# A change to a kernel

A Trainium2 kernel in raw Bass. Each change is traced through the code before it is run; then its result is given, and at the end why.

## The inputs

From the reference program:

~~~python
kernel_name = 'mk_xattn_ffn_d1_seqx_r4_7472c3'
~~~

The reference program's inputs, by name, type and shape:

~~~text
x: float32 [64, 128, 512]
ctx_2048: float32 [64, 128, 512]
L0_xattn_Wq: float32 [512, 2048]
L0_xattn_Wk: float32 [512, 512]
L0_xattn_Wv: float32 [512, 512]
L0_xattn_Wo: float32 [2048, 512]
L0_xattn_q_norm_w: float32 [128]
L0_xattn_k_norm_w: float32 [128]
L0_ffn_gate_w: float32 [12, 512]
L0_ffn_w1: float32 [12, 64, 512]
L0_ffn_w2: float32 [12, 512, 64]
L0_ffn_w3: float32 [12, 64, 512]
~~~

## The kernel

This version passes the check below. Parts that the changes do not touch are left out, as marked.

~~~python
from contextlib import ExitStack
import numpy as np
import concourse.bass as bass
from concourse import mybir
from concourse.alu_op_type import AluOpType as ALU
NB, SEQ, HID = 64, 128, 512
NH, NG, HD = 16, 4, 128
HPG = NH // NG
NC = HID // 128
NU = NB * NG
T = NB * SEQ
E, F = 12, 64
CAP = -(-T * 5 // (4 * E))
NT = -(-CAP // 128)
assert CAP % NT == 0
CP = NT * 128
STRIDE = 2 * CP
LIST1 = E * STRIDE
ROWS = LIST1 + E * CP
BIG = 1 << 20
# ... lines 21 to 27 stand in the diff
    with ExitStack() as ctx:
        def sb(name, shape, dt=f32):
# ... lines 30 to 41 stand in the diff
        d_join = [sem("d_joined_even"), sem("d_joined_odd")]
        d_join0 = [sem("d_joined_0"), sem("d_joined_1")]
        d_w13 = [sem(f"d_w13_{i}") for i in range(2)]
# ... lines 45 to 60 stand in the diff
        CNT = [(NT + 1) // 2, NT // 2]
        PAIRS = E // 2
        def join(eng, e):
            n = eng.value_load(first_n[0:1, e:e + 1], min_val=0, max_val=CAP)
            eng.dma_start(table_d[bass.ds(n + e * STRIDE, CP), :],
                          table_d[LIST1 + e * CP:LIST1 + (e + 1) * CP, :]).then_inc(
                              d_join0[e] if e < 2 else d_join[e % 2], 16)
        @block.sync
        def _(sp):
# ... lines 70 to 76 stand in the diff
                sp.dma_start(from_i[i][0:FULL, :, :], entries(j, i)).then_inc(d_from[i], 16)
            def load_to(j, i):
# ... lines 79 to 90 stand in the diff
            for i in range(2):
                load_w13(0, i)
                load_w2(0, i)
            sp.wait_ge(s_n, 1)
            join(sp, 0)
            join(sp, 2)
            sp.wait_ge(s_z, 4)
            sp.wait_ge(d_join0[0], 16)
            load_from(0, 0)
            join(sp, 4)
            sp.wait_ge(d_join0[1], 16)
            load_from(0, 1)
            for e in range(6, E, 2):
                join(sp, e)
            for i in range(2):
# ... lines 106 to 112 stand in the diff
            with sp.Fori(0, PAIRS - 2) as j:
                for i in range(2):
                    ahead_3(j, i)
                    ahead_2(j, i)
            ahead_3(PAIRS - 2, 0)
            ahead_2(PAIRS - 2, 0)
            ahead_2(PAIRS - 2, 1)
        @block.gpsimd
        def _(pool):
            def gather(j, i):
                wait_apart(pool, (d_from[i], 16 * j + 16), (xg_used[i], j))
                for t in range(NT):
# ... lines 125 to 131 stand in the diff
                for t in range(NT):
                    wait_apart(pool, (yev_done[t % 2], CNT[t % 2] * e + t // 2 + 1))
                    nc.gpsimd.indirect_dma_start(
                        out=out, out_offset=bass.IndirectOffsetOnAxis(ap=to_i[i][:, t, 0:1], axis=0),
                        in_=yb[i][:, t, :], in_offset=None, compute_op=ALU.add).then_inc(d_add[i], 16)
            for tile in from_i + to_i:
                nc.gpsimd.memset(tile[:, :, 1], 0)
                nc.gpsimd.iota(tile[:, :, 0], pattern=[[1, NT]], base=T, channel_multiplier=NT).then_inc(s_z, 1)
            for i in range(2):
                nc.gpsimd.memset(xg[i][:, :, :], 0.0).then_inc(s_z, 1)
            pool.wait_ge(s_z, 6)
            for e in range(3):
                gather(e // 2, e % 2)
            for e in range(2):
                gather((e + 3) // 2, (e + 3) % 2)
                scatter_add(0, e)
            with pool.Fori(1, PAIRS - 2) as j:
                for i in range(2):
                    gather(j + 1 + i, 1 - i)
                    scatter_add(j, i)
            gather(PAIRS - 1, 1)
            for e in range(E - 4, E):
                scatter_add(e // 2, e % 2)
            for i in range(2):
                pool.wait_ge(d_add[i], 16 * NT * PAIRS)
        @block.tensor
# ... lines 158 to 165 stand in the diff
                                                 xg[i][:, t, c * 128:(c + 1) * 128], ident[:, :])
                    tr.then_inc(tr_done, 1)
            def up(j, i):
                e = 2 * j + i
                pe.wait_ge(tr_done, NT * (e + 1))
                pe.sem_inc(xg_used[i], 1)
                pe.wait_ge(d_w13[i], 16 * (j + 1))
                for k, (lo, hi) in enumerate(HALF):
                    pe.wait_ge(ev_done, NT * e + hi // 128)
                    wait(pe, g_done, 2 * e)
                    for c in range(NC):
                        mm = nc.tensor.matmul(H_B[k][:, 0:hi - lo], w13_s[i][:, c, :], xgT[:, c, lo:hi],
                                              start=(c == 0), stop=(c == NC - 1))
# ... lines 179 to 186 stand in the diff
                        for q in range(2):
# ... lines 188 to 197 stand in the diff
                    up(j + i, 1 - i)
                down(j, i)
            nc.tensor.matmul(pb[0][:, 0:2 * E], ones_b[:, :], macc[:, :], start=True, stop=True).then_inc(s_tot, 1)
            transposes(0, 0)
            up(0, 0)
            step(0, 0)
            step(0, 1)
            with pe.Fori(1, PAIRS - 1) as j:
                step(j, 0)
                step(j, 1)
            step(PAIRS - 1, 0)
            step(PAIRS - 1, 1, more=False)
        def weigh_outputs(eng, scaled, p, j, i, between=None):
            e = 2 * j + i
            wait(eng, d_to[i], 16 * j + 16)
            wait(eng, d_add[i], 16 * NT * j)
            for n, t in enumerate(range(p, NT, 2)):
                eng.wait_ge(y_done[p], CNT[p] * e + n + 1)
                scaled(yb[i][:, t, :], Y_B[t % 3][:, :], to_i[i][:, t, 1:2].bitcast(f32)).then_inc(yev_done[p], 1)
                if between and n == 1:
# ... lines 218 to 224 stand in the diff
                    act.wait_ge(tr_done, NT * e + t + 1)
                    nc.scalar.copy(xgT[:, :, t * 128:(t + 1) * 128],
# ... lines 227 to 249 stand in the diff
                step(j, 0)
                step(j, 1)
            step(PAIRS - 1, 0)
            step(PAIRS - 1, 1, more=False)
        @block.vector
# ... lines 255 to 261 stand in the diff
                                            ALU.mult).then_inc(g_done, 1)
            def silu(j, i):
                e = 2 * j + i
# ... lines 265 to 274 stand in the diff
                weigh_outputs(dve, lambda o, x, w: nc.vector.tensor_scalar(o, x, w, None, ALU.mult), 1, j, i)
                if more:
                    silu(j + i, 1 - i)
            dve.wait_ge(s_tot, 1)
            nc.vector.tensor_scalar(tot[:, :], pb[0][:, 0:E], float(CAP), None, ALU.min).then_inc(s_min, 1)
            dve.wait_ge(s_min, 1)
            nc.vector.tensor_copy(first_n[:, :], tot[:, :]).then_inc(s_n, 1)
            products(0, 0)
            silu(0, 0)
            step(0, 0)
            step(0, 1)
            with dve.Fori(1, PAIRS - 1) as j:
                step(j, 0)
                step(j, 1)
            step(PAIRS - 1, 0)
            step(PAIRS - 1, 1, more=False)
def build(nc, x, xT, cT, wq, wk, wv, wo, qw, kw, gateT, w13, w2T, out):
    f32, f32r, bf16, i32, u32 = (mybir.dt.float32, mybir.dt.float32r, mybir.dt.bfloat16,
                                 mybir.dt.int32, mybir.dt.uint32)
    ACT = mybir.ActivationFunctionType
    AX = mybir.AxisListType
    xn2_d = nc.dram_tensor("xn2_scratch", (T, HID), f32, kind="Internal").ap()
    table_d = nc.dram_tensor("token_table", (ROWS, 2), i32, kind="Internal").ap()
    def wait(eng, sem, n, apart=False):
        if isinstance(n, int) and n <= 0:
            return
        if apart:
            wait_apart(eng, (sem, n))
        else:
            eng.wait_ge(sem, n)
    def wait_apart(eng, *pairs):
        with ExitStack() as regs:
            values = []
            for s, n in pairs:
                if not isinstance(n, int):
                    reg = regs.enter_context(eng.register(f"wait_{s.name}_{nc.next_id()}"))
                    eng.reg_add(reg, n, 0)
                    n = reg
                values.append((s, n))
            eng.wait_ge(s_const, 1)
            for s, n in values:
                if not (isinstance(n, int) and n <= 0):
                    eng.wait_ge(s, n)
    keep = ExitStack()
    with keep:
        def sem(name):
            return keep.enter_context(nc.semaphore(name))
        def psum(name):
            return keep.enter_context(nc.psum_tensor(name, [128, 512], f32))
        ident = keep.enter_context(nc.sbuf_tensor("ident", [128, 128], f32))
        ones_b = keep.enter_context(nc.sbuf_tensor("ones_b", [128, 128], bf16))
        macc = keep.enter_context(nc.sbuf_tensor("macc", [128, 2 * E], bf16))
        pb = [psum(f"pb{i}") for i in range(8)]
        s_table, s_const = sem("s_table_scattered"), sem("s_const")
        with ExitStack() as ctx:
            def sb(name, shape, dt=f32):
                return ctx.enter_context(nc.sbuf_tensor(name, shape, dt))
            wqp = [sb(f"wq_{p}", [128, NC, NH * HD], f32r) for p in ("hi", "lo")]
            wkvp = [sb(f"wkv_{p}", [128, 2, NC, NG * HD], f32r) for p in ("hi", "lo")]
            wop = [sb(f"wo_{p}", [128, NH, HID], f32r) for p in ("hi", "lo")]
            xp = [sb(f"x_{p}", [128, NC, 128], f32r) for p in ("hi", "lo")]
            cp = [sb(f"c_{p}", [128, NC, 128], f32r) for p in ("hi", "lo")]
            qp = [sb(f"q_{p}", [128, HPG, 128], f32r) for p in ("hi", "lo")]
            k_parts = sb("k_parts", [128, NG, 2, 128], f32r)
            kp = [k_parts[:, :, p, :] for p in range(2)]
            vp = [sb(f"v_{p}", [128, NG, HD], f32r) for p in ("hi", "lo")]
            ptp = [sb(f"pt_{p}", [128, HPG, 128], f32r) for p in ("hi", "lo")]
            otp = [sb(f"ot_{p}", [128, HPG, 128], f32r) for p in ("hi", "lo")]
            work = sb("work", [128, 8, 512])
            q_nat, probs, k_nat, xn2 = (work[:, i, :] for i in range(4))
            raw, x_stat, x_res = (work[:, i, :] for i in range(4, 7))
            junk = work[:, 7, :].rearrange("p (h t) -> p h t", h=4)
            xn2T = k_nat
            tri = sb("tri", [128, 128], bf16)
            gate = sb("gate", [128, NC, E])
            iota12 = sb("iota12", [128, E])
            mean_w = sb("mean_w", [128, 128])
            sentinel = sb("sentinel", [128, NT, 2], i32)
            small = sb("small", [128, 160])
            at = [0]
# ... lines 355 to 368 left out
            dst, tokf, entry = sm(2, i32), sm(1), sm(4, i32)
# ... lines 370 to 377 left out
            df_done, e10_done, den_done, w0_done, w1_done = (sem(n) for n in (
# ... lines 379 to 412 left out
            def lot_parts(l):
                kind, n = LOTS[l]
                cols = slice(n * 128, (n + 1) * 128)
                if kind in "kv":
                    return [w[:, "kv".index(kind), :, cols] for w in wkvp]
                if kind == "q":
                    return [w[:, :, cols] for w in wqp]
# ... lines 420 to 425 left out
            def _(sp):
# ... lines 427 to 450 left out
                for l, (kind, n) in enumerate(LOTS):
# ... lines 452 to 458 left out
                    cols = slice(n * 128, (n + 1) * 128)
                    src = (wo[cols, :] if kind == "o" else wq_v[:, :, cols] if kind == "q"
                           else wkv_v["kv".index(kind)][:, :, cols])
                    sp.dma_start(stage(l), src).then_inc(d_w[l % NST], 16)
                sp.wait_ge(s_const, 1)
                sp.dma_start(table_d[LIST1:, :].rearrange("(e p t) o -> p e (t o)", p=128, t=NT),
                             sentinel[:, :, :].rearrange("p t o -> p (t o)")[:, None, :].broadcast_to(
                                 [128, E, 2 * NT])).then_inc(d_sent, 16)
                sp.dma_start(out[T:T + CP, :], x.rearrange("b t n -> (b t) n")[0:CP, :]).then_inc(d_sent, 16)
# ... lines 468 to 482 left out
                with sp.Fori(2, NB - 1) as b:
                    body(b)
                body(NB - 1, last=True)
                store_x1(NB - 1)
                store_xn2(NB - 1)
                sp.wait_ge(d_x1, 16 * NB)
                sp.wait_ge(d_xn2, 16 * NB)
                sp.wait_ge(d_sent, 32)
            @block.tensor
            def _(pe):
# ... lines 493 to 571 left out
                def attend(b, g):
# ... lines 573 to 578 left out
                    for n, (a, b_) in enumerate(PARTS):
# ... lines 580 to 582 left out
                def out_project(b, g, h):
# ... lines 584 to 589 left out
                    for n, (a, b_) in enumerate(PARTS):
# ... lines 591 to 663 left out
                with pe.Fori(2, NB - 1) as b:
                    body(b)
                body(NB - 1, last=True)
                attend(NB - 1, NG - 1)
                for h in range(HPG):
                    out_project(NB - 1, NG - 1, h)
                transpose_x(NB - 1, last=True)
                route(NB - 1)
                positions(NB - 1, last=True)
            @block.scalar
            def _(act):
                raw_v = raw.rearrange("p (c t) -> p c t", c=NC)
                def split_c(b):
                    wait(act, d_c, 16 * (b + 1))
                    wait(act, v_done, b)
                    nc.scalar.copy(cp[0][:, :, :], raw_v).then_inc(c_hi, 1)
                def split_x(b):
                    wait(act, d_x, 16 * (b + 1))
                    wait(act, q_done, 4 * b)
                    nc.scalar.copy(xp[0][:, :, :], raw_v).then_inc(x_hi, 1)
                def copy_k(b):
# ... lines 685 to 687 left out
                    nc.scalar.copy(k_nat, Q_B[:, :]).then_inc(k_cp, 1)
# ... lines 689 to 695 left out
                def split_v(b):
                    wait(act, v_done, b + 1)
                    wait(act, ot_done, 4 * b)
                    nc.scalar.copy(vp[0][:, :, :], V_B[:, :].rearrange("p (g t) -> p g t", g=NG)).then_inc(v_hi, 1)
                def copy_q(b, g):
# ... lines 701 to 704 left out
                    nc.scalar.copy(q_nat, Q_B[:, :]).then_inc(q_cp, 1)
                def split_q(b, g):
# ... lines 707 to 709 left out
                    nc.scalar.copy(qp[0][:, :, :], QT_B[:, :].rearrange("p (h t) -> p h t", h=HPG)).then_inc(q_hi, 1)
                def copy_s2(b, g):
                    u = 4 * b + g
                    wait(act, pt_done, u)
                    for k, done in enumerate((sc_half, sc_done)):
                        wait(act, done, u + 1)
                        nc.scalar.copy(probs[:, 256 * k:256 * k + 256].rearrange("p (h t) -> p h t", h=2),
# ... lines 717 to 726 left out
                def split_p(b, g):
# ... lines 728 to 730 left out
                    nc.scalar.copy(ptp[0][:, :, :], PT_B[:, :].rearrange("p (h t) -> p h t", h=HPG)).then_inc(pt_hi, 1)
                def split_o(b, g):
# ... lines 733 to 735 left out
                    nc.scalar.copy(otp[0][:, :, :], OT_B[:, :].rearrange("p (h t) -> p h t", h=HPG)).then_inc(ot_hi, 1)
# ... lines 737 to 740 left out
                def copy_xt(b, keys_after=True):
# ... lines 742 to 744 left out
                    nc.scalar.copy(xn2T, V_B[:, :]).then_inc(xt_cp, 1)
                for l, (kind, n) in enumerate(LOTS):
# ... lines 747 to 750 left out
                    nc.scalar.copy(lot_parts(l)[0], stage(l)).then_inc(w_hi, 1)
# ... lines 752 to 788 left out
                with act.Fori(2, NB - 1) as b:
                    body(b)
                body(NB - 1, last=True)
                split_o(NB - 1, NG - 1)
                copy_xt(NB - 1, keys_after=False)
                exp_diff(NB - 1)
            @block.vector
            def _(dve):
                def minus(part, whole):
                    return nc.vector.tensor_tensor(part[1], whole, part[0].bitcast(f32), ALU.subtract)
                nc.vector.memset(mean_w[:, :], 1.0 / HID).then_inc(s_mw, 1)
# ... lines 800 to 804 left out
                nc.vector.tensor_tensor(wqk, qw_s, kw_s, ALU.mult).then_inc(wqk_done, 1)
# ... lines 806 to 823 left out
                def square_k(b):
# ... lines 825 to 827 left out
                    for g in range(NG):
                        kk = k_nat[:, g * 128:(g + 1) * 128]
                        sq = nc.vector.tensor_tensor_reduce(out=junk[:, g, :], in0=kk, in1=kk, scale=1.0, scalar=0.0,
                                                            op0=ALU.mult, op1=ALU.add, accum_out=k_ssq[:, g:g + 1])
                    sq.then_inc(k_sq, 1)
                def scale_k(b):
                    wait(dve, k_r, b + 1)
                    kv = k_nat.rearrange("p (g t) -> p g t", g=NG)
                    nc.vector.tensor_tensor(kv, kv, k_rms[:, :, None].broadcast_to([128, NG, 128]),
                                            ALU.mult).then_inc(k_sc, 1)
                def split_k(b):
                    wait(dve, k_hi, b + 1)
                    nc.vector.scalar_tensor_tensor(out=kp[1], in0=view(Q_B), scalar=wqk,
                                                   in1=kp[0].bitcast(f32), op0=ALU.mult,
                                                   op1=ALU.subtract).then_inc(k_lo, 1)
# ... lines 843 to 845 left out
                def square_q(b, g):
# ... lines 847 to 851 left out
                    for h in range(HPG):
                        qq = q_nat[:, h * 128:(h + 1) * 128]
                        sq = nc.vector.tensor_tensor_reduce(out=junk[:, h, :], in0=qq, in1=qq, scale=1.0, scalar=0.0,
                                                            op0=ALU.mult, op1=ALU.add, accum_out=q_ssq[:, h:h + 1])
# ... lines 856 to 859 left out
                def maxima(b, g):
# ... lines 861 to 874 left out
                    nc.vector.scalar_tensor_tensor(out=nmax, in0=smax, scalar=-1.0, in1=q_rms,
                                                   op0=ALU.mult, op1=ALU.mult).then_inc(nm_done, 1)
                def normalise(b, g):
# ... lines 878 to 880 left out
                    nc.vector.reciprocal(rsums, psums).then_inc(rs_done, 1)
                    wait(dve, rs_done, u + 1)
                    pv = probs.rearrange("p (h t) -> p h t", h=HPG)
                    nc.vector.tensor_tensor(pv, pv, rsums[:, :, None].broadcast_to([128, HPG, 128]),
                                            ALU.mult).then_inc(p_done, 1)
# ... lines 886 to 902 left out
                def norm2(b):
# ... lines 904 to 906 left out
                    nc.vector.tensor_scalar(xn2, x_res, mv_2[:, 0:1], rstd_2, ALU.subtract,
                                            ALU.mult).then_inc(xn2_done, 1)
# ... lines 909 to 911 left out
                def choose(b):
# ... lines 913 to 919 left out
                    nc.vector.tensor_tensor(diff, top8[:, 1:2], top8[:, 0:1], ALU.subtract).then_inc(df_done, 1)
# ... lines 921 to 926 left out
                def count(b):
                    wait(dve, pos_done, b + 1)
                    wait(dve, p2, b)
                    nc.vector.tensor_tensor(posm, OT_B[:, 0:2 * E], mask, ALU.mult).then_inc(pm, 1)
                    wait(dve, mac, b + 1)
                    nc.vector.tensor_tensor(macc[:, :], macc[:, :], mask, ALU.add).then_inc(mac, 1)
                def place(b):
                    wait(dve, e10_done, b + 1)
                    nc.vector.tensor_scalar(den, e10, 1.0, None, ALU.add).then_inc(den_done, 1)
                    wait(dve, pm, b + 1)
                    nc.vector.tensor_reduce(pos2, posm.rearrange("p (k e) -> p k e", k=2), AX.X,
                                            ALU.add).then_inc(p2, 1)
                    wait(dve, den_done, b + 1)
                    wait(dve, s_table, 32 * b)
                    nc.vector.reciprocal(entry_t[:, 0, 1:2].bitcast(f32), den).then_inc(w0_done, 1)
                    wait(dve, p2, b + 1)
                    nc.vector.tensor_scalar(over, pos2, float(CAP), float(BIG), ALU.is_ge, ALU.mult).then_inc(ov, 1)
                    wait(dve, w0_done, b + 1)
                    nc.vector.tensor_tensor(entry_t[:, 1, 1:2].bitcast(f32), entry_t[:, 0, 1:2].bitcast(f32), e10,
                                            ALU.mult).then_inc(w1_done, 1)
                    wait(dve, ov, b + 1)
                    nc.vector.tensor_tensor(over, over, pos2, ALU.add).then_inc(ovb, 1)
                    wait(dve, tok_n, b)
                    nc.vector.tensor_copy(entry_t[:, :, 0], tokf.broadcast_to([128, 2])).then_inc(tok_i, 1)
                    wait(dve, ovb, b + 1)
                    nc.vector.scalar_tensor_tensor(out=over[:, 0:1], in0=idxf[:, 0:1], scalar=float(STRIDE),
                                                   in1=over[:, 0:1], op0=ALU.mult, op1=ALU.add)
                    nc.vector.scalar_tensor_tensor(out=over[:, 1:2], in0=idxf[:, 1:2], scalar=float(CP),
                                                   in1=over[:, 1:2], op0=ALU.mult, op1=ALU.add).then_inc(d0, 1)
                    wait(dve, tok_i, b + 1)
                    nc.vector.tensor_scalar(tokf, tokf, 128.0, None, ALU.add).then_inc(tok_n, 1)
                    wait(dve, d0, b + 1)
                    nc.vector.tensor_tensor(dst, over, list_off, ALU.add).then_inc(dst_rdy, 1)
                for l in range(NLOT):
                    if l + 1 < NLOT and LOTS[l + 1][0] == "q":
                        n, part = LOTS[l + 1][1], stage(l + 1)
                        dve.wait_ge(w_mean, n + 1)
                        nc.vector.tensor_tensor(part, part, mean_cols(n)[:, None, :].broadcast_to([128, NC, 128]),
                                                ALU.subtract).then_inc(w_cent, 1)
                    dve.wait_ge(w_hi, l + 1)
                    hi, lo = lot_parts(l)
                    nc.vector.tensor_tensor(lo, stage(l), hi.bitcast(f32), ALU.subtract).then_inc(w_lo, 1)
                    if l == V_IN - 1:
                        split_c(0)
                    if l == Q_IN + 2 * NG - 1:
                        split_x(0)
                        stats_x(0)
                dve.wait_ge(s_const, 1)
                dve.wait_ge(w_lo, NLOT)
                square_k(0)
                square_q(0, 0)
                scale_k(0)
                split_k(0)
                split_q(0, 0)
                def body(b, first=False, last=False):
                    early = isinstance(b, int) and b < 2
                    for g in range(NG):
                        prev = (b, g - 1) if g else (b - 1, NG - 1)
                        nxt = (b, g + 1) if g < NG - 1 else (b + 1, 0)
                        if g == 3 and not first:
                            copy_logits(b - 1)
                        maxima(b, g)
                        if not (first and g == 0):
                            split_o(*prev)
                        if g == 1 and not first:
                            residual(b - 1)
                        if g == 2 and not first:
                            norm2(b - 1)
                        if g == 3 and not early:
                            place(b - 2)
                        if g == 3 and not first:
                            choose(b - 1)
                        normalise(b, g)
                        if g == 3 and not last:
                            split_x(b + 1)
                            square_k(b + 1)
                            stats_x(b + 1)
                            scale_k(b + 1)
                        if not (last and g == NG - 1):
                            square_q(*nxt)
                        if g == 0:
                            split_v(b)
                        if g == 3 and not last:
                            split_k(b + 1)
                        if not (last and g == NG - 1):
                            split_q(*nxt)
                        split_p(b, g)
                        if g == 0 and not last:
                            split_c(b + 1)
                        if g == 1 and not first:
                            stats_2(b - 1)
                        if g == 3 and not first:
                            count(b - 1)
                body(0, first=True)
                body(1)
# ... lines 1022 to 1033 stand in the diff
            @block.gpsimd
            def _(pool):
                nc.gpsimd.memset(ident[:, :], 0.0)
                nc.gpsimd.memset(ones_b[:, :], 1.0)
                nc.gpsimd.memset(tri[:, :], 1.0)
                nc.gpsimd.iota(iota12[:, :], pattern=[[1, E]], base=0, channel_multiplier=0,
                               allow_small_or_imprecise_dtypes=True)
                nc.gpsimd.iota(tokf, pattern=[[0, 1]], base=0, channel_multiplier=1,
                               allow_small_or_imprecise_dtypes=True)
                nc.gpsimd.memset(sentinel[:, :, 1], 0)
                nc.gpsimd.iota(sentinel[:, :, 0], pattern=[[1, NT]], base=T,
                               channel_multiplier=NT).then_inc(s_zero, 1)
                pool.wait_ge(s_zero, 1)
                nc.gpsimd.affine_select(out=ident[:, :], in_=ident[:, :], compare_op=ALU.not_equal, fill=1.0,
                                        base=0, pattern=[[-1, 128]], channel_multiplier=1)
                nc.gpsimd.affine_select(out=tri[:, :], in_=tri[:, :], compare_op=ALU.is_gt, fill=0.0,
                                        base=0, pattern=[[1, 128]], channel_multiplier=-1).then_inc(s_const, 1)
                def eps_of_x(b):
                    wait(pool, mvx_done, b + 1, apart=True)
                    nc.gpsimd.tensor_scalar(eps_x, mv_x[:, 1:2], HD * ATTN_EPS, HD * ATTN_EPS * LN_EPS,
                                            ALU.mult, ALU.add).then_inc(eps_done, 1)
                def rms_k(b):
                    wait(pool, k_sq, b + 1, apart=True)
                    nc.gpsimd.tensor_scalar(k_ms, k_ssq, 1.0 / HD, ATTN_EPS, ALU.mult, ALU.add).then_inc(k_m, 1)
                    wait(pool, k_m, b + 1)
                    wait(pool, k_sc, b)
                    nc.gpsimd.tensor_tensor(k_rms, k_ms, neghalf, ALU.pow).then_inc(k_r, 1)
                def rms_q(b, g):
                    u = 4 * b + g
                    wait(pool, q_sq, u + 1)
                    if g == 0:
                        wait(pool, eps_done, b + 1)
                    nc.gpsimd.tensor_tensor(q_ms, q_ssq, eps_x.broadcast_to([128, HPG]), ALU.add).then_inc(q_m, 1)
                    wait(pool, q_m, u + 1)
                    wait(pool, exp_done, u)
                    nc.gpsimd.tensor_tensor(q_rms, q_ms, neghalf, ALU.pow).then_inc(q_r, 1)
                def rstd2(b):
                    wait(pool, mv2_done, b + 1, apart=True)
                    nc.gpsimd.tensor_scalar(ve_2, mv_2[:, 1:2], LN_EPS, None, ALU.add).then_inc(ve2_done, 1)
                    wait(pool, ve2_done, b + 1)
                    wait(pool, xn2_done, b)
                    nc.gpsimd.tensor_tensor(rstd_2, ve_2, neghalf[:, 0:1], ALU.pow).then_inc(r2_done, 1)
                def scatter(b):
                    wait_apart(pool, (dst_rdy, b + 1), (w1_done, b + 1))
                    for k in range(2):
                        nc.gpsimd.indirect_dma_start(
                            out=table_d, out_offset=bass.IndirectOffsetOnAxis(ap=dst[:, k:k + 1], axis=0),
                            in_=entry_t[:, k, :], in_offset=None, bounds_check=ROWS - 1,
                            oob_is_err=False).then_inc(s_table, 16)
                pool.wait_ge(mac, 1)
                eps_of_x(0)
                rms_k(0)
                rms_q(0, 0)
                def body(b, first=False, last=False):
                    early = isinstance(b, int) and b < 2
                    for g in range(NG):
                        nxt = (b, g + 1) if g < NG - 1 else (b + 1, 0)
                        if g == 3 and not last:
                            rms_k(b + 1)
                            eps_of_x(b + 1)
                        if not (last and g == NG - 1):
                            rms_q(*nxt)
                        if g == 1 and not first:
                            rstd2(b - 1)
                        if g == 3 and not early:
                            scatter(b - 2)
                body(0, first=True)
                body(1)
                pool.wait_ge(d_sent, 32)
# ... lines 1103 to 1110 stand in the diff
                            macc=macc, xn2_d=xn2_d, table_d=table_d), w13=w13, w2T=w2T, out=out)
    return nc
def kernel(x, ctx_2048, L0_xattn_Wq, L0_xattn_Wk, L0_xattn_Wv, L0_xattn_Wo, L0_xattn_q_norm_w,
           L0_xattn_k_norm_w, L0_ffn_gate_w, L0_ffn_w1, L0_ffn_w2, L0_ffn_w3):
    import concourse.bacc as bacc
    from concourse.bass_utils import run_bass_kernel_spmd
    def by_width(a):
        a = np.asarray(a)
        return np.ascontiguousarray(a.reshape(NB, SEQ, NC, 128).transpose(0, 3, 2, 1))
    def pieces(a):
        return np.ascontiguousarray(a.reshape(NC, 128, -1).transpose(1, 0, 2))
    w1, w2, w3 = (np.asarray(a) for a in (L0_ffn_w1, L0_ffn_w2, L0_ffn_w3))
    w13 = np.concatenate([w1, w3], axis=1).transpose(0, 2, 1)
    w13 = np.ascontiguousarray(w13.reshape(E, NC, 128, 2 * F).transpose(0, 2, 1, 3))
    arrays = {
        "x": np.ascontiguousarray(x), "xT": by_width(x), "cT": by_width(ctx_2048),
        "wq": np.ascontiguousarray(L0_xattn_Wq), "wk": np.ascontiguousarray(L0_xattn_Wk),
        "wv": np.ascontiguousarray(L0_xattn_Wv), "wo": np.ascontiguousarray(L0_xattn_Wo),
        "qw": np.asarray(L0_xattn_q_norm_w).reshape(HD, 1), "kw": np.asarray(L0_xattn_k_norm_w).reshape(HD, 1),
        "gateT": pieces(np.asarray(L0_ffn_gate_w).T), "w13": w13,
        "w2T": np.ascontiguousarray(w2.transpose(0, 2, 1)),
    }
    nc = bacc.Bacc("TRN2", target_bir_lowering=False, num_devices=1)
    aps = {n: nc.dram_tensor(n, a.shape, mybir.dt.from_np(a.dtype), kind="ExternalInput").ap()
           for n, a in arrays.items()}
    out = nc.dram_tensor("out", (T + CP, HID), mybir.dt.float32, kind="ExternalOutput").ap()
    build(nc, out=out, **aps)
    result = run_bass_kernel_spmd(nc, [arrays], core_ids=[0])
    return result.results[0]["out"][:T].reshape(NB, SEQ, HID)
~~~

## The check

Each version is built for the chip and then run in the instruction-level simulator with its race detector on. The run must end, and the outputs must be finite and agree with the reference within bounds. A version can fail by a data race, a semaphore race, a deadlock, NaN or inf, wrong values, a read of memory that it has not written, or a refusal by the build. The simulator fills memory that was never written with NaN and refuses most reads of bytes that still belong to an earlier tile.

## Change 1, to the kernel above

~~~diff
--- before.py
+++ after.py
@@ -21,7 +21,7 @@
 ATTN_EPS, LN_EPS = 1e-6, 1e-5
 LOWEST = float(np.finfo(np.float32).min)
 def experts(nc, gt, w13, w2T, out):
-    f32, i32 = mybir.dt.float32, mybir.dt.int32
+    f32, f32r, i32 = mybir.dt.float32, mybir.dt.float32r, mybir.dt.int32
     ACT = mybir.ActivationFunctionType
     wait, wait_apart, sem, pb, ident, ones_b, macc, xn2_d, table_d = (gt[k] for k in (
         "wait", "wait_apart", "sem", "pb", "ident", "ones_b", "macc", "xn2_d", "table_d"))
@@ -30,12 +30,13 @@
             return ctx.enter_context(nc.sbuf_tensor(name, shape, dt))
         tot, first_n = sb("tot", [128, E]), sb("first_n", [128, E], i32)
         w13_s = [sb(f"w13_{i}", [128, NC, 2 * F]) for i in range(2)]
-        w2_s = [sb(f"w2_{i}", [F, HID]) for i in range(2)]
+        w2_s = [sb(f"w2_{i}", [2 * F, HID]) for i in range(2)]
+        w2_hi, w2_lo, h_parts = sb("w2_hi", [2 * F, HID], f32r), sb("w2_lo", [F, HID], f32r), sb("h_parts", [2 * F, CP], f32r)
         from_i = [sb(f"from_{i}", [128, NT, 2], i32) for i in range(2)]
         to_i = [sb(f"to_{i}", [128, NT, 2], i32) for i in range(2)]
         xg = [sb(f"xg_{i}", [128, NT, HID]) for i in range(2)]
         xgT = sb("xgT", [128, NC, CP])
-        h3, g13, eg, hT = (sb(nm, [F, CP]) for nm in ("h3", "g13", "eg", "hT"))
+        h3, g13, eg = (sb(nm, [F, CP]) for nm in ("h3", "g13", "eg"))
         yb = [sb(f"yb_{i}", [128, NT, HID]) for i in range(2)]
         T_B, H_B, Y_B = pb[0:3], pb[3:5], pb[5:8]
         s_tot, s_min, s_n = sem("totals_done"), sem("totals_clipped"), sem("first_n_done")
@@ -45,16 +46,16 @@
         d_w2 = [sem(f"d_w2_{i}") for i in range(2)]
         d_from = [sem(f"d_from{i}") for i in range(2)]
         d_to = [sem(f"d_to{i}") for i in range(2)]
-        d_g = [sem(f"d_gathered{i}") for i in range(2)]
+        d_g = [[sem(f"d_gathered{i}_{t}") for t in range(NT)] for i in range(2)]
         d_add = [sem(f"d_added{i}") for i in range(2)]
-        w2_used = [sem(f"w2_used{i}") for i in range(2)]
+        w2_hi_done, w2_lo_done, down_done = sem("w2_hi_done"), sem("w2_lo_done"), sem("down_done")
         xg_used = [sem(f"xg_used{i}") for i in range(2)]
         s_z = sem("xg_zeroed")
         tr_done, ev_done = sem("xg_transposed"), sem("xgT_copied")
         y_done = [sem("y_even"), sem("y_odd")]
         yev_done = [sem("yb_even"), sem("yb_odd")]
-        h_done, h3_done, g_done, e_done, dn_done, rc_done, hs_done = (sem(nm) for nm in (
-            "h_done", "h3_copied", "g13_done", "exp_g_done", "den_done", "recip_done", "h_silu_done"))
+        h_done, h3_done, g_done, e_done, dn_done, rc_done, hs_done, hh_done, hl_done = (sem(nm) for nm in (
+            "h_done", "h3_copied", "g13_done", "exp_g_done", "den_done", "recip_done", "h_silu_done", "h_hi", "h_lo"))
         block = ctx.enter_context(nc.Block())
         FULL = CAP // NT
         HALF = [(0, 512), (512, CP)]
@@ -70,7 +71,8 @@
             def load_w13(j, i):
                 sp.dma_start(w13_s[i][:, :, :], w13[2 * j + i]).then_inc(d_w13[i], 16)
             def load_w2(j, i):
-                sp.dma_start(w2_s[i][:, :], w2T[2 * j + i]).then_inc(d_w2[i], 16)
+                for half in (slice(0, F), slice(F, 2 * F)):
+                    sp.dma_start(w2_s[i][half, :], w2T[2 * j + i]).then_inc(d_w2[i], 16)
             def entries(j, i):
                 return table_d[bass.ds((2 * j + i) * STRIDE, CAP), :].rearrange("(p t) o -> p t o", t=NT)
             def load_from(j, i):
@@ -79,12 +81,12 @@
                 sp.dma_start(to_i[i][0:FULL, :, :], entries(j, i)).then_inc(d_to[i], 16)
             def ahead_3(j, i):
                 n = (j + 1 + i, 1 - i)
-                wait_apart(sp, (d_g[1 - i], 16 * NT * (j + i + 1)))
+                wait_apart(sp, (xg_used[1 - i], j + i + 1))
                 load_from(*n)
                 wait_apart(sp, (h_done, 2 * (2 * j + i + 2)))
                 load_w13(*n)
             def ahead_2(j, i):
-                wait_apart(sp, (w2_used[i], j + 1))
+                wait_apart(sp, (w2_lo_done, 2 * j + i + 1))
                 load_w2(j + 1, i)
                 wait_apart(sp, (d_add[i], 16 * NT * (j + 1)))
                 load_to(j + 1, i)
@@ -106,7 +108,7 @@
                 load_to(0, i)
             for p in range(2):
                 sp.wait_ge(d_join[p], 16 * (E // 2 - 1))
-            sp.wait_ge(d_g[0], 16 * NT)
+            sp.wait_ge(xg_used[0], 1)
             load_from(1, 0)
             sp.wait_ge(h_done, 2)
             load_w13(1, 0)
@@ -125,7 +127,7 @@
                     nc.gpsimd.indirect_dma_start(
                         out=xg[i][:, t, :], out_offset=None, in_=xn2_d,
                         in_offset=bass.IndirectOffsetOnAxis(ap=from_i[i][:, t, 0:1], axis=0),
-                        bounds_check=T - 1, oob_is_err=False).then_inc(d_g[i], 16)
+                        bounds_check=T - 1, oob_is_err=False).then_inc(d_g[i][t], 16)
             def scatter_add(j, i):
                 e = 2 * j + i
                 wait_apart(pool, (d_to[i], 16 * j + 16), (d_add[1 - i], 16 * NT * (j + i)))
@@ -158,8 +160,8 @@
         def _(pe):
             def transposes(j, i):
                 e = 2 * j + i
-                pe.wait_ge(d_g[i], 16 * NT * (j + 1))
                 for t in range(NT):
+                    pe.wait_ge(d_g[i][t], 16 * (j + 1))
                     wait(pe, ev_done, NT * e + max(0, t - 2))
                     for c in range(NC):
                         tr = nc.tensor.transpose(T_B[t % 3][:, c * 128:(c + 1) * 128],
@@ -179,8 +181,7 @@
                     mm.then_inc(h_done, 1)
             def down(j, i):
                 e = 2 * j + i
-                pe.wait_ge(d_w2[i], 16 * (j + 1))
-                pe.wait_ge(hs_done, e + 1)
+                pe.wait_ge(w2_lo_done, e + 1)
                 for t in range(NT):
                     p = t % 2
                     if t < 3:
@@ -188,10 +189,13 @@
                             wait(pe, yev_done[q], CNT[q] * e)
                     else:
                         pe.wait_ge(yev_done[1 - p], CNT[1 - p] * e + (t - 3) // 2 + 1)
-                    nc.tensor.matmul(Y_B[t % 3][:, :], hT[:, t * 128:(t + 1) * 128], w2_s[i][:, :],
-                                     start=True, stop=True).then_inc(y_done[p], 1)
+                    cols = slice(t * 128, (t + 1) * 128)
+                    pe.wait_ge(hl_done, 2 * e + (1 if cols.stop <= 512 else 2))
+                    nc.tensor.matmul(Y_B[t % 3][:, :], h_parts[:, cols], w2_hi[:, :], start=True, stop=False)
+                    nc.tensor.matmul(Y_B[t % 3][:, :], h_parts[0:F, cols], w2_lo[:, :],
+                                     start=False, stop=True).then_inc(y_done[p], 1)
                 pe.wait_ge(y_done[(NT - 1) % 2], CNT[(NT - 1) % 2] * (e + 1))
-                pe.sem_inc(w2_used[i], 1)
+                pe.sem_inc(down_done, 1)
             def step(j, i, more=True):
                 if more:
                     transposes(j + i, 1 - i)
@@ -218,7 +222,12 @@
                     between()
         @block.scalar
         def _(act):
-            def first_half(j, i):
+            def split_h(e, k):
+                lo, hi = HALF[k]
+                act.wait_ge(hs_done, 2 * e + k + 1)
+                wait(act, down_done, e)
+                nc.scalar.copy(h_parts[0:F, lo:hi], g13[:, lo:hi]).then_inc(hh_done, 1)
+            def first_half(j, i, more=True):
                 e = 2 * j + i
                 wait(act, h_done, 2 * e)
                 for t in range(NT):
@@ -227,23 +236,35 @@
                                    T_B[t % 3][:, :].rearrange("p (c t) -> p c t", c=NC)).then_inc(ev_done, 1)
                 wait(act, g_done, 2 * e)
                 for k, (lo, hi) in enumerate(HALF):
+                    if more:
+                        split_h(e - 1, k)
                     act.wait_ge(h_done, 2 * e + k + 1)
                     nc.scalar.copy(h3[:, lo:hi], H_B[k][F:2 * F, 0:hi - lo]).then_inc(h3_done, 1)
+            def split_w2(j, i):
+                act.wait_ge(d_w2[i], 32 * (j + 1))
+                wait(act, down_done, 2 * j + i)
+                nc.scalar.copy(w2_hi[:, :], w2_s[i][:, :]).then_inc(w2_hi_done, 1)
             def exp_g(j, i):
                 e = 2 * j + i
                 act.wait_ge(g_done, 2 * e + 2)
-                wait(act, hs_done, e)
+                wait(act, hs_done, 2 * e)
                 nc.scalar.activation(eg[:, :], g13[:, :], ACT.Exp, scale=-1.0).then_inc(e_done, 1)
             def step(j, i, more=True):
                 if more:
                     first_half(j + i, 1 - i)
+                else:
+                    for k in range(2):
+                        split_h(2 * j + i, k)
                 weigh_outputs(act, lambda o, x, w: nc.scalar.activation(o, x, ACT.Copy, scale=w), 0, j, i,
                               between=(lambda: exp_g(j + i, 1 - i)) if more else None)
+                if more:
+                    split_w2(j + i, 1 - i)
             act.wait_ge(s_n, 1)
             for e in range(1, E, 2):
                 join(act, e)
-            first_half(0, 0)
+            first_half(0, 0, more=False)
             exp_g(0, 0)
+            split_w2(0, 0)
             step(0, 0)
             step(0, 1)
             with act.Fori(1, PAIRS - 1) as j:
@@ -255,7 +276,7 @@
         def _(dve):
             def products(j, i):
                 e = 2 * j + i
-                wait(dve, hs_done, e)
+                wait(dve, hl_done, 2 * e)
                 for k, (lo, hi) in enumerate(HALF):
                     dve.wait_ge(h3_done, 2 * e + k + 1)
                     nc.vector.tensor_tensor(g13[:, lo:hi], H_B[k][0:F, 0:hi - lo], h3[:, lo:hi],
@@ -265,10 +286,18 @@
                 dve.wait_ge(e_done, e + 1)
                 nc.vector.tensor_scalar(eg[:, :], eg[:, :], 1.0, None, ALU.add).then_inc(dn_done, 1)
                 dve.wait_ge(dn_done, e + 1)
-                nc.vector.reciprocal(eg[:, :], eg[:, :]).then_inc(rc_done, 1)
-                dve.wait_ge(rc_done, e + 1)
-                wait(dve, w2_used[(1 - i)], j + i)
-                nc.vector.tensor_tensor(hT[:, :], g13[:, :], eg[:, :], ALU.mult).then_inc(hs_done, 1)
+                for k, (lo, hi) in enumerate(HALF):
+                    nc.vector.reciprocal(eg[:, lo:hi], eg[:, lo:hi]).then_inc(rc_done, 1)
+                    dve.wait_ge(rc_done, 2 * e + k + 1)
+                    nc.vector.tensor_tensor(g13[:, lo:hi], g13[:, lo:hi], eg[:, lo:hi], ALU.mult).then_inc(hs_done, 1)
+                    if k == 0:
+                        dve.wait_ge(w2_hi_done, e + 1)
+                        nc.vector.tensor_tensor(w2_lo[:, :], w2_s[i][0:F, :], w2_hi[0:F, :].bitcast(f32),
+                                                ALU.subtract).then_inc(w2_lo_done, 1)
+                for k, (lo, hi) in enumerate(HALF):
+                    dve.wait_ge(hh_done, 2 * e + k + 1)
+                    nc.vector.tensor_tensor(h_parts[F:2 * F, lo:hi], g13[:, lo:hi], h_parts[0:F, lo:hi].bitcast(f32),
+                                            ALU.subtract).then_inc(hl_done, 1)
             def step(j, i, more=True):
                 if more:
                     products(j + i, 1 - i)
@@ -1022,12 +1051,12 @@
                 with dve.Fori(2, NB - 1) as b:
                     body(b)
                 body(NB - 1, last=True)
+                place(NB - 2)
                 split_o(NB - 1, NG - 1)
                 residual(NB - 1)
                 stats_2(NB - 1)
                 norm2(NB - 1)
                 copy_logits(NB - 1)
-                place(NB - 2)
                 choose(NB - 1)
                 count(NB - 1)
                 place(NB - 1)
@@ -1103,8 +1132,8 @@
                 with pool.Fori(2, NB - 1) as b:
                     body(b)
                 body(NB - 1, last=True)
+                scatter(NB - 2)
                 rstd2(NB - 1)
-                scatter(NB - 2)
                 scatter(NB - 1)
                 pool.wait_ge(s_table, 32 * NB)
         experts(nc, gt=dict(wait=wait, wait_apart=wait_apart, sem=sem, pb=pb, ident=ident, ones_b=ones_b,
~~~

### Trace

1. Hunks in order.
   - `experts` gains `f32r`. `w2_s` doubles to `[2F, HID]`. `w2_hi`, `w2_lo` and `h_parts` are new, and `hT` goes.
   - `d_g` becomes one semaphore per (i, t). `w2_used` becomes `w2_hi_done`, `w2_lo_done`, `down_done`. `hh_done` and `hl_done` are added.
   - `load_w2` issues two DMAs. `ahead_3` and the sync prologue wait on `xg_used` instead of `d_g`; `ahead_2` waits on `w2_lo_done`.
   - The gather increments `d_g[i][t]`, and the transposes wait per t.
   - `down` runs two matmuls per tile and waits on `w2_lo_done` and `hl_done`.
   - Scalar gains `split_h` and `split_w2`; `exp_g` counts `hs_done` by two.
   - Vector: `products` waits on `hl_done`; `silu` works by halves, in place in `g13`, and writes `w2_lo` and the lower part of `h_parts`.
   - Phase one's tail: `place(NB - 2)` and `scatter(NB - 2)` move earlier.

2. Sizes. CAP = 854, NT = 7, CP = 896, FULL = 122, CNT = [4, 3], HALF = (0,512), (512,896), PAIRS = 6. Growth is 2 KiB each for `w2_s` (none per partition, only rows), `w2_hi` and `w2_lo`; correcting that, `w2_s` keeps its bytes per partition, `h_parts` replaces `hT`, so growth is 4 KiB against roughly 95 KiB in use. Semaphores grow by 12 + 1 + 2 = 15. The phase-one total is partly left out, but nothing printed comes near the 256 on the core, of which some are reserved.

3. Per-tile gathers. Can `from_i` be overwritten while a gather reads it? `load_from` of expert e+3 waits `(xg_used[1 - i], j + i + 1)`. For j=0, i=0 that is `xg_used[1] >= 1`; for i=1, `xg_used[0] >= 2`; for j=3, i=1, `xg_used[0] >= 5`, before n=(5,0). `pe.sem_inc(xg_used[i], 1)` stands after `pe.wait_ge(tr_done, NT * (e + 1))`, and the transposes waited on all seven `d_g[i][t]` at 16(j+1). So every gather of that expert has landed. The next gather into `xg[i]` still waits `xg_used[i]`, so each `d_g[i][t]` has one DMA in flight.

4. Does the later wait starve the sync engine? `xg_used` rises at the start of `up`, before its `d_w13` wait. In the prologue `xg_used[0] >= 1` needs only gather 0, whose list was loaded earlier. Gather e+3 already had to wait for `xg_used` of expert e+1, so no new edge closes a ring.

5. `w2` loads. Each call adds 32 to `d_w2[i]`; scalar waits `32 * (j + 1)`, the full sum of both DMAs, so a partial count cannot pass. Reload of `w2_s[i]` waits `w2_lo_done >= 2j+i+1`. That increment follows vector's read of `w2_s[i][0:F, :]`, and vector had waited `w2_hi_done >= e + 1`, after scalar's read of all 128 rows. Both readers are finished. The last reload, `ahead_2(4, 1)`, feeds expert 11.

6. `w2_hi` and `w2_lo` reuse. `split_w2` for expert e waits `down_done >= e`. `down_done` follows `y_done[0] >= 4(e+1)`, the t=6 matmul; the Trainium skill's TensorE page states that matmuls complete in program order, so t=5 and all reads of both halves are done. Vector's old read of `w2_hi` came before `w2_lo_done`, which `down` waited on. Vector writes `w2_lo` after `w2_hi_done`, hence after the same `down`.

7. `h_parts`. `split_h(e, k)` waits `hs_done >= 2e+k+1` and `down_done >= e`. Vector writes rows 64 to 127 after `hh_done >= 2e+k+1`, so it inherits both waits. PE waits `hl_done` 2e+1 for t = 0..3 (stop ≤ 512) and 2e+2 for t = 4..6, so no half is read early. The rows give h_hi·w_hi + h_lo·w_hi, then h_hi·w_lo with `start=False` in the same bank: the intended three products. The duplicated lower rows of `w2_hi` come from the second DMA.

8. Operands. Both inputs of the two new subtractions start at partition 0, one quadrant; the `h_parts[F:2 * F]` output starts at 64, a quadrant boundary. The f32r tiles are all written by scalar or vector with f32r outputs, not by bitcast. Each output of a matmul in `down` is 512 fp32, one bank.

9. In-place `g13`. Vector multiplies into `g13` after `e_done`, so the exponential has finished reading. `products` of the next expert waits `hl_done >= 2e`, which implies both `split_h` copies and vector's own residue reads. `eg` is rewritten after `hs_done >= 2e`, both halves of the previous expert. `reciprocal` reaches the multiply through `rc_done` 2e+k+1.

10. Deadlock across scalar and vector, first trip. Scalar: `first_half(0,0,more=False)`, `exp_g`, `split_w2(0,0)`. Vector: `silu(0,0)` gets `w2_hi_done` 1, finishes `hs_done` 2, and stops at `hh_done` 1. Scalar goes on to `first_half(0,1)`: its seven copies need PE transposes of expert 1, which PE does before `down(0,0)`; then `split_h(0,0)` passes. `h_done` 3 comes from `up(0,1)`, which needs `g_done` 2 and not `silu`. Then `split_h(0,1)`, `hl_done` 2, `down(0,0)` runs. Vector's `products(0,1)` gets its `h3_done`.
    A middle expert repeats this: `split_h(e)` needs `down(e-1)`, whose two weighers come before it on scalar and before `silu(e)` on vector. Last: `silu(11)` waits `hh_done` 23, served by the `more=False` branch after `split_w2(11)`, with `down_done` 11 from `step(5, 0)`. No ring.

11. Phase-one tail. Is `place(62)` ready that early? `count(62)` and `choose(62)` sit in vector's body 63; `scatter(61)` sits in Pool's body 63, giving `s_table` 1984. Scalar's body is left out, but its tail holds only `exp_diff(NB - 1)`, so 62 lies before it. `idxf` is rewritten by `choose(63)`, still after `place(62)`. Pool's `scatter(62)` needs only that `place`; `rstd2(63)` comes after it, and vector's `stats_2(63)` comes after `place(62)`, so both queues agree.

12. Forecast: no fault found. The riskiest new access is scalar's rewrite of `h_parts` and `w2_hi` under a running `down`; `wait(act, down_done, e)` in `split_h` and `wait(act, down_done, 2 * j + i)` in `split_w2` close it. What is left is the unprinted scalar body and the semaphore total. The version should pass.

Verdict before the run: it passes the check (chance of passing: 89 in 100).

### Result

The version passed the check.

## Why change 1 passed

A near version deadlocked:

~~~text
DeadlockException: Deadlock detected!
simulate(): machine quiescent with 20 timeline(s) still parked — deadlock:
  Core 0: ACT waits for PE, PE waits for DVE, DVE waits for ACT.
  The program has branches, so an instruction said to be still to come may never run.
  Core 0: ACT is stuck at I-4898 (TensorCopy, kernel.py:239): down_done (Sem228) is 0 and must be >= 1. PE I-4268 (EventSemaphore, just before kernel.p
~~~

From that version to this one:

~~~diff
--- before.py
+++ after.py
@@ -235,7 +235,4 @@
                     nc.scalar.copy(xgT[:, :, t * 128:(t + 1) * 128],
                                    T_B[t % 3][:, :].rearrange("p (c t) -> p c t", c=NC)).then_inc(ev_done, 1)
-                act.wait_ge(d_w2[i], 32 * (j + 1))
-                wait(act, down_done, e)
-                nc.scalar.copy(w2_hi[:, :], w2_s[i][:, :]).then_inc(w2_hi_done, 1)
                 wait(act, g_done, 2 * e)
                 for k, (lo, hi) in enumerate(HALF):
@@ -244,4 +241,8 @@
                     act.wait_ge(h_done, 2 * e + k + 1)
                     nc.scalar.copy(h3[:, lo:hi], H_B[k][F:2 * F, 0:hi - lo]).then_inc(h3_done, 1)
+            def split_w2(j, i):
+                act.wait_ge(d_w2[i], 32 * (j + 1))
+                wait(act, down_done, 2 * j + i)
+                nc.scalar.copy(w2_hi[:, :], w2_s[i][:, :]).then_inc(w2_hi_done, 1)
             def exp_g(j, i):
                 e = 2 * j + i
@@ -257,4 +258,6 @@
                 weigh_outputs(act, lambda o, x, w: nc.scalar.activation(o, x, ACT.Copy, scale=w), 0, j, i,
                               between=(lambda: exp_g(j + i, 1 - i)) if more else None)
+                if more:
+                    split_w2(j + i, 1 - i)
             act.wait_ge(s_n, 1)
             for e in range(1, E, 2):
@@ -262,4 +265,5 @@
             first_half(0, 0, more=False)
             exp_g(0, 0)
+            split_w2(0, 0)
             step(0, 0)
             step(0, 1)
~~~

The easiest break is where scalar refills `w2_hi`. `split_w2` waits `down_done >= e` (`wait(act, down_done, 2 * j + i)`), so it needs `down(e-1)` finished. PE's `down(e-1)` waits `hl_done`; vector's `silu(e-1)` reaches `hl_done` only after `hh_done`; and `hh_done` comes from scalar's own `split_h(e-1, k)`. Scalar must therefore issue `split_h(e-1)` before that wait.

In this version `step` calls `first_half`, which holds `split_h(e - 1, k)`, then `weigh_outputs`, then `split_w2(j + i, 1 - i)`, so the order holds.

The near version had the same wait inside `first_half`, ahead of the `split_h` loop. For expert 1, ACT stopped there: "down_done (Sem228) is 0 and must be >= 1". `down(0, 0)` was parked, likely at `hl_done >= 1`, because `w2_lo_done` 1 could already come from expert 0's refill, whose `down_done` wait is skipped at 0. Vector was likely parked at `hh_done >= 1`, owed by the `split_h(0, 0)` behind the stuck copy. That is the message's ring: ACT on PE, PE on DVE, DVE on ACT. The message is cut off, so the PE and DVE waits come from the code.

The Trainium skill's PSUM page gives the deciding rule: ScalarE's queue is strict FIFO, so an increment behind a blocked wait cannot arrive until that wait is met.

On a chip. No chip run of this version is shown, and a pass in the simulator leaves that open.

The trace in hindsight. The forecast was right. Step 10 decided it: it ran `split_h(0,0)` before `down(0,0)` and put `split_w2(11)` ahead of the last split, though it did not name the refill's place after `split_h` as the risk.

Step 4 is false in "needs only gather 0": `xg_used[0]` follows all seven transposes, and `wait(pe, ev_done, NT * e + max(0, t - 2))` also needs scalar's copies from t = 3. No ring follows.

Step 11 is false in "its tail holds only `exp_diff(NB - 1)`": the tail also calls `split_o` and `copy_xt`.

Steps 2 and 11 rested on left-out lines for the semaphore total and scalar's body. The pass settles that the build accepts the totals and that the reordered tail ends in the simulator. The near version's message numbers `down_done` as Sem228, so the margin under 256 may be smaller than step 2 suggests.

To carry over. When a buffer's refill waits for its last consumer, check that the refilling engine has already issued everything that consumer still needs, here `split_h` and `weigh_outputs` before the `down_done` wait in `split_w2`.
